# A change to a kernel

A Trainium2 kernel in Tile for eight cores. Each change is traced through the code before it is run; then its result is given, and at the end why.

## The inputs

From the reference program:

~~~python
kernel_name = 'mk_adj_preln_d2_adj_512_a17071'
~~~

The reference program's inputs, by name, type and shape, before any split over the cores:

~~~text
x: bfloat16 [32, 512, 512]
adj: bfloat16 [512, 512]
L0_gnn_Wq: bfloat16 [512, 512]
L0_gnn_bq: bfloat16 [512]
L0_gnn_Wk: bfloat16 [512, 512]
L0_gnn_bk: bfloat16 [512]
L0_gnn_Wv: bfloat16 [512, 512]
L0_gnn_bv: bfloat16 [512]
L1_gnn_weight: bfloat16 [512, 512]
L1_gnn_bias: bfloat16 [512]
~~~

## The kernel

This version passes the check below.

~~~python
from concourse import mybir
import concourse.bass as bass
from concourse import replica_groups as rg
from concourse.masks import make_identity
ACT = mybir.ActivationFunctionType
ALU = mybir.AluOpType
F32 = mybir.dt.float32
BF16 = mybir.dt.bfloat16
NB = 4
T = 4
D = 512
H = 8
HD = 64
VW = HD + 1
EPS = 1e-5
def input_shard_spec():
    return {"x": (("core_a", "core_b", "hbm"), None, None)}
def kernel(tc, ins, outs):
    nc = tc.nc
    out = outs[0]
    x = ins["x"]
    from contextlib import ExitStack
    with ExitStack() as st:
        const = st.enter_context(tc.tile_pool(name="const", bufs=1))
        work = st.enter_context(tc.tile_pool(name="work", bufs=2))
        small = st.enter_context(tc.tile_pool(name="small", bufs=4))
        psS = st.enter_context(tc.tile_pool(name="psS", bufs=2, space=bass.MemoryType.PSUM))
        psV = st.enter_context(tc.tile_pool(name="psV", bufs=1, space=bass.MemoryType.PSUM))
        psG = st.enter_context(tc.tile_pool(name="psG", bufs=3, space=bass.MemoryType.PSUM))
        xs = [const.tile([128, T, D], BF16, name=f"x{b}") for b in range(NB)]
        xv = [x[b].rearrange("(p i) d -> p i d", p=128) for b in range(NB)]
        wq = const.tile([128, 4, D], BF16, name="wq")
        wk = const.tile([128, 4, D], BF16, name="wk")
        wv = const.tile([128, 4, D], BF16, name="wv")
        wl = const.tile([128, 4, D], BF16, name="wl")
        adj = const.tile([128, T, D], BF16, name="adj")
        bqk = const.tile([128, 2, 4], BF16, name="bqk")
        bv = const.tile([128, D], BF16, name="bv")
        bl = const.tile([128, D], BF16, name="bl")
        wview = lambda k: ins[k].rearrange("(c p) o -> p c o", p=128)
        for i in range(T):
            eng = nc.sync if i % 2 == 0 else nc.scalar
            eng.dma_start(out=xs[0][:, i, :], in_=xv[0][:, i, :])
        nc.sync.dma_start(out=wq[:], in_=wview("L0_gnn_Wq"))
        nc.scalar.dma_start(out=wk[:], in_=wview("L0_gnn_Wk"))
        with nc.allow_non_contiguous_dma("per-partition biases"):
            nc.sync.dma_start(out=bqk[:, 0, :], in_=ins["L0_gnn_bq"].rearrange("(c p) -> p c", p=128))
            nc.sync.dma_start(out=bqk[:, 1, :], in_=ins["L0_gnn_bk"].rearrange("(c p) -> p c", p=128))
        nc.sync.dma_start(out=adj[:], in_=ins["adj"].rearrange("(p i) m -> p i m", p=128))
        nc.sync.dma_start(out=wv[:], in_=wview("L0_gnn_Wv"))
        nc.sync.dma_start(out=bv[:], in_=ins["L0_gnn_bv"][:].partition_broadcast(128))
        nc.sync.dma_start(out=xs[1][:], in_=xv[1])
        nc.sync.dma_start(out=wl[:], in_=wview("L1_gnn_weight"))
        nc.sync.dma_start(out=bl[:], in_=ins["L1_gnn_bias"][:].partition_broadcast(128))
        nc.sync.dma_start(out=xs[2][:], in_=xv[2])
        nc.sync.dma_start(out=xs[3][:], in_=xv[3])
        ident = const.tile([128, 128], BF16, name="ident")
        make_identity(nc, ident[:])
        mhalf = const.tile([128, 4], F32, name="mhalf")
        nc.gpsimd.memset(mhalf[:], -0.5)
        vaug = [const.tile([128, T, H, VW], BF16, name=f"vaug{k}") for k in range(2)]
        for k in range(2):
            nc.gpsimd.memset(vaug[k][:, :, :, HD:VW], 1.0)
        adjT = const.tile([128, T, D], BF16, name="adjT")
        maskT = const.tile([128, T, D], BF16, name="maskT")
        dis = const.tile([128, T], F32, name="dis")
        rcp_all = const.tile([128, NB, T, H], F32, name="rcp_all")
        def stats(src, i, mv):
            st6 = small.tile([128, 6], F32, name="st6", bufs=8)
            nc.vector.bn_stats(st6[:], src[:, i, :])
            nc.vector.bn_aggr(mv[:, i, :], st6[:])
        def rsqrt(mv, rstd, sl):
            ve = small.tile([128, T], F32, name="ve")
            n = sl.stop - sl.start
            nc.vector.tensor_scalar(ve[:, 0:n], mv[:, sl, 1], EPS, None, op0=ALU.add)
            nc.gpsimd.tensor_tensor(rstd[:, sl], ve[:, 0:n], mhalf[:, 0:n], op=ALU.pow)
        hTs, QTs, KTs, x2s = {}, {}, {}, {}
        xns, ln1s = {}, {}
        def ln1_stats(b, i):
            if i == 0:
                ln1s[b] = (small.tile([128, T, 2], F32, name="mv1"), small.tile([128, T], F32, name="rstd1"))
                xns[b] = work.tile([128, T, D], BF16, name="xn")
            stats(xs[b], i, ln1s[b][0])
        def ln1_rsqrt(b, i0, i1):
            rsqrt(*ln1s[b], slice(i0, i1))
        def ln1_apply(b, i):
            mv, rstd = ln1s[b]
            nc.vector.tensor_scalar(xns[b][:, i, :], xs[b][:, i, :], mv[:, i, 0:1], rstd[:, i:i + 1],
                                    op0=ALU.subtract, op1=ALU.mult)
        def transp(b, half):
            if half == 0:
                hTs[b] = work.tile([128, 4, D], BF16, name="hT")
            ps = psG.tile([128, 2, D], BF16, name="psg")
            for c in range(2):
                for i in range(T):
                    dt = 2 * half + c
                    nc.tensor.transpose(ps[:, c, i * 128:(i + 1) * 128], xns[b][:, i, dt * 128:(dt + 1) * 128], ident[:])
            nc.scalar.activation(hTs[b][:, 2 * half:2 * half + 2, :], ps[:], ACT.Relu)
        def proj_qk(b, p, which):
            dst = QTs if which == 0 else KTs
            if p == 0:
                dst[b] = work.tile([128, 4, D], BF16, name="QT" if which == 0 else "KT")
            w = wq if which == 0 else wk
            ps = psG.tile([128, D], F32, name="psg")
            for c in range(4):
                nc.tensor.matmul(ps[:], w[:, c, p * 128:(p + 1) * 128], hTs[b][:, c, :], start=c == 0, stop=c == 3)
            if which == 0 or p % 2 == 0:
                nc.scalar.activation(dst[b][:, p, :], ps[:], ACT.Identity, bias=bqk[:, which, p:p + 1])
            else:
                nc.vector.tensor_scalar(dst[b][:, p, :], ps[:], bqk[:, 1, p:p + 1], None, op0=ALU.add)
        def proj_v(b, j):
            ps = psG.tile([128, D], F32, name="psg")
            for c in range(4):
                nc.tensor.matmul(ps[:], hTs[b][:, c, j * 128:(j + 1) * 128], wv[:, c, :], start=c == 0, stop=c == 3)
            nc.scalar.copy(vaug[b % 2][:, j, :, 0:HD], ps[:].rearrange("p (h d) -> p h d", h=H))
        ws = {}
        def scores(b, p, g):
            if g == 0:
                ws[b, p] = work.tile([128, T, 2, D], BF16, name="w")
            w = ws[b, p]
            tiles = []
            for jj in range(2):
                j = 2 * g + jj
                ps = psS.tile([128, 2, D], F32, name="pss")
                for hh in range(2):
                    r = slice(64 * hh, 64 * hh + 64)
                    nc.tensor.matmul(ps[:, hh, :], KTs[b][r, p, j * 128:(j + 1) * 128], QTs[b][r, p, :], start=True, stop=True)
                tiles.append((j, ps))
            for j, ps in tiles:
                nc.scalar.activation(w[:, j, :, :], ps[:], ACT.Exp, scale=0.125)
        def masks(b, p, g):
            w = ws[b, p]
            for j in range(2 * g, 2 * g + 2):
                nc.vector.tensor_tensor(w[:, j, :, :], w[:, j, :, :],
                                        maskT[:, j, :].unsqueeze(1).to_broadcast([128, 2, D]), op=ALU.mult)
        def attend(b, p, half):
            if p == 0 and half == 0:
                x2s[b] = work.tile([128, T, D], BF16, name="x2", bufs=3)
            w = ws[b, p]
            ps = psV.tile([128, 2, 2, VW], F32, name="psv")
            for ii in range(2):
                i = 2 * half + ii
                for hh in range(2):
                    for j in range(T):
                        nc.tensor.matmul(ps[:, ii, hh, :], w[:, j, hh, i * 128:(i + 1) * 128],
                                         vaug[b % 2][:, j, 2 * p + hh, :], start=j == 0, stop=j == T - 1)
            rc = rcp_all[:, b, 2 * half:2 * half + 2, 2 * p:2 * p + 2]
            nc.vector.reciprocal(rc, ps[:, :, :, HD])
            o = x2s[b][:, 2 * half:2 * half + 2, p * 128:(p + 1) * 128].rearrange("p i (h d) -> p i h d", h=2)
            nc.vector.tensor_tensor(o, ps[:, :, :, 0:HD], rc.unsqueeze(3).to_broadcast([128, 2, 2, HD]), op=ALU.mult)
        xb1s, h2s, aTs = {}, {}, {}
        def resid1(b):
            xb1 = work.tile([128, T, D], BF16, name="xb1")
            nc.gpsimd.tensor_tensor(xb1[:], xs[b][:], bv[:].unsqueeze(1).to_broadcast([128, T, D]), op=ALU.add)
            xb1s[b] = xb1
        ln2s = {}
        def ln2_stats(b, i):
            if i == 0:
                ln2s[b] = (small.tile([128, T, 2], F32, name="mv2"), small.tile([128, T], F32, name="rstd2"),
                           small.tile([128, T], F32, name="nmr"))
                h2s[b] = work.tile([128, T, D], BF16, name="h2")
            x2 = x2s[b]
            nc.vector.tensor_tensor(x2[:, i, :], x2[:, i, :], xb1s[b][:, i, :], op=ALU.add)
            stats(x2, i, ln2s[b][0])
        def ln2_rsqrt(b, i0, i1):
            rsqrt(ln2s[b][0], ln2s[b][1], slice(i0, i1))
        def ln2_apply(b, i0, i1):
            mv, rstd, nmr = ln2s[b]
            sl = slice(i0, i1)
            nc.vector.scalar_tensor_tensor(nmr[:, sl], mv[:, sl, 0], -1.0, rstd[:, sl], op0=ALU.mult, op1=ALU.mult)
            for i in range(i0, i1):
                nc.scalar.activation(h2s[b][:, i, :], x2s[b][:, i, :], ACT.Relu, bias=nmr[:, i:i + 1], scale=rstd[:, i:i + 1])
        def ln2_bias(b):
            nc.gpsimd.tensor_tensor(x2s[b][:], x2s[b][:], bl[:].unsqueeze(1).to_broadcast([128, T, D]), op=ALU.add)
        def agg(b, c):
            if c == 0:
                aTs[b] = work.tile([128, 4, D], BF16, name="aT")
            ps = psG.tile([128, D], F32, name="psg")
            for m in range(T):
                nc.tensor.matmul(ps[:], h2s[b][:, m, c * 128:(c + 1) * 128], adjT[:, m, :], start=m == 0, stop=m == T - 1)
            nc.scalar.copy(aTs[b][:, c, :], ps[:])
        def agg_cols(b, i):
            if i == 0:
                aTs[b] = work.tile([128, 4, D], BF16, name="aT")
            ps = psG.tile([128, 4, 128], F32, name="psg")
            for c in range(4):
                for m in range(T):
                    nc.tensor.matmul(ps[:, c, :], h2s[b][:, m, c * 128:(c + 1) * 128], adjT[:, m, i * 128:(i + 1) * 128],
                                     start=m == 0, stop=m == T - 1)
            nc.scalar.copy(aTs[b][:, :, i * 128:(i + 1) * 128], ps[:])
        outs_sb = {}
        def outp(b, i):
            if i == 0:
                outs_sb[b] = work.tile([128, T, D], BF16, name="osb", bufs=2)
            ps = psG.tile([128, D], F32, name="psg")
            for c in range(4):
                nc.tensor.matmul(ps[:], aTs[b][:, c, i * 128:(i + 1) * 128], wl[:, c, :], start=c == 0, stop=c == 3)
            nc.vector.scalar_tensor_tensor(outs_sb[b][:, i, :], ps[:], dis[:, i:i + 1], x2s[b][:, i, :],
                                           op0=ALU.mult, op1=ALU.add)
        ov = out.rearrange("(r b) (p i) d -> b p r i d", r=8, p=128)
        recv_pool = st.enter_context(tc.tile_pool(name="recv", bufs=1))
        dram_pool = st.enter_context(tc.tile_pool(name="recvd", bufs=1, space=bass.MemoryType.DRAM))
        last = recv_pool.tile([128, 7, T, D], BF16, name="last")
        early = [dram_pool.tile([7, 128, T * D], BF16, name=f"early{b}") for b in range(NB - 1)]
        CH = 4
        cc = st.enter_context(tc.collective(replica_groups=[list(range(8))], sems=NB - 1 + CH,
                                            shared_outs=[last[:]] + [e[:] for e in early]))
        def send(b, piece=None):
            osb = outs_sb[b]
            if piece is None:
                sl = slice(0, T)
                sem = cc.sems[b]
            else:
                sl = slice(piece * T // CH, (piece + 1) * T // CH)
                sem = cc.sems[NB - 1 + piece]
            nc.sync.dma_start(out=ov[b][:, 0, sl, :], in_=osb[:, sl, :])
            for arm in tc.SwitchCoreId([mybir.EngineType.Pool, mybir.EngineType.SP], n=128):
                base = arm.logical - arm.logical % 8
                phys = [rg.logical_to_physical_core_id(base + r, arm.node_id_4) for r in range(8)]
                r = arm.logical % 8
                if r:
                    to = rg.CoreAddress.from_physical(phys[0])
                    mask = rg.get_dma_mask_from_physical(phys[r], phys[0])
                    if piece is None:
                        dst = early[b][r - 1]
                        src = osb[:].rearrange("p i d -> p (i d)")
                    else:
                        dst, src = last[:, r - 1, sl, :], osb[:, sl, :]
                    cc.remote_dma(dst, src, remote_sem=sem, pid=to.pnc, routing_id=to.rid, dma_engine_mask=mask)
                else:
                    total = sum(bin(rg.get_dma_mask_from_physical(phys[q], phys[0])).count("1") for q in range(1, 8))
                    got = early[b][:] if piece is None else last[:]
                    if b == 0:
                        cc.wait_entry_barrier(synchronizes=[got])
                    cc.wait_inc(sem, total, acquire=[got])
                    if piece is None:
                        dst = out.rearrange("(r b) (p i) d -> b r p (i d)", r=8, p=128)[b][1:8]
                        nc.sync.dma_start(out=dst, in_=got)
                    else:
                        nc.sync.dma_start(out=ov[b][:, 1:8, sl, :], in_=last[:, :, sl, :])
        deg = small.tile([128, T], F32, name="deg")
        pos = small.tile([128, T], F32, name="pos")
        def adj_transp(half):
            ps = psG.tile([128, 2, D], BF16, name="psg")
            cols = adj[:].rearrange("p i (q j) -> p i q j", j=T)
            for c in range(2):
                j = 2 * half + c
                for i in range(T):
                    nc.tensor.transpose(ps[:, c, i * 128:(i + 1) * 128], cols[:, i, :, j], ident[:])
            sl = slice(2 * half, 2 * half + 2)
            nc.scalar.copy(adjT[:, sl, :], ps[:])
            nc.vector.tensor_scalar(maskT[:, sl, :], adjT[:, sl, :], 0.0, None, op0=ALU.not_equal)
        def degrees():
            nc.vector.tensor_reduce(deg[:], adj[:], axis=mybir.AxisListType.X, op=ALU.add)
            nc.vector.tensor_scalar(pos[:], deg[:], 0.0, None, op0=ALU.is_gt)
            nc.vector.tensor_scalar(deg[:], deg[:], 1e-30, None, op0=ALU.max)
            nc.gpsimd.tensor_tensor(dis[:], deg[:], mhalf[:], op=ALU.pow)
        def adj_scale():
            nc.vector.tensor_tensor(dis[:], dis[:], pos[:], op=ALU.mult)
            for j in range(T):
                nc.vector.tensor_scalar(adjT[:, j, :], adjT[:, j, :], dis[:, j:j + 1], None, op0=ALU.mult)
        def p_pieces(b):
            qk = lambda p: [lambda: proj_qk(b, p, 0), lambda: proj_qk(b, p, 1)]
            tr = [lambda: transp(b, 0), lambda: transp(b, 1)]
            v = [lambda j=j: proj_v(b, j) for j in range(T)]
            if b == 0:
                return tr + qk(0) + v + qk(1) + qk(2) + qk(3)
            return tr + qk(0) + qk(1) + v + qk(2) + qk(3)
        def l_pieces(b):
            r = [lambda c=c: agg(b, c) for c in range(4)]
            return r + [lambda i=i: outp(b, i) for i in range(3)] + [lambda: (outp(b, 3), send(b))]
        def v_pieces(b):
            v = {s: [] for s in range(8)}
            if b == 0:
                v[0] += [lambda i=i: ln1_stats(1, i) for i in range(2)]
                v[1] += [lambda i=i: ln1_stats(1, i) for i in range(2, T)] + [lambda: ln1_rsqrt(1, 0, T)]
                v[2] += [lambda i=i: ln1_apply(1, i) for i in range(T)]
                v[3] += [degrees]
                v[6] += [adj_scale]
            else:
                v[1] += [lambda i=i: ln2_stats(b - 1, i) for i in range(2)] + [lambda: ln2_rsqrt(b - 1, 0, 2)]
                v[2] += [lambda i=i: ln2_stats(b - 1, i) for i in range(2, T)] + [lambda: ln2_rsqrt(b - 1, 2, T)]
                v[2] += [lambda: ln2_apply(b - 1, 0, 2)]
                v[3] += [lambda: ln2_apply(b - 1, 2, T), lambda: ln2_bias(b - 1)]
            if b + 2 < NB:
                v[4] += [lambda i=i: ln1_stats(b + 2, i) for i in range(2)]
                v[5] += [lambda i=i: ln1_stats(b + 2, i) for i in range(2, T)] + [lambda: ln1_rsqrt(b + 2, 0, T)]
                v[6] += [lambda i=i: ln1_apply(b + 2, i) for i in range(2)]
                v[7] += [lambda i=i: ln1_apply(b + 2, i) for i in range(2, T)]
            v[5] += [lambda: resid1(b)]
            return v
        ET = mybir.EngineType
        with tc.manual_schedule(engines={ET.PE, ET.DVE, ET.Activation, ET.Pool, ET.SP}):
            for i in range(3):
                ln1_stats(0, i)
                ln1_rsqrt(0, i, i + 1)
            ln1_apply(0, 0)
            ln1_stats(0, 3)
            ln1_rsqrt(0, 3, 4)
            for i in range(1, T):
                ln1_apply(0, i)
            first = p_pieces(0)
            for f in first[:4]:
                f()
            adj_transp(0)
            adj_transp(1)
            lag = []
            for b in range(NB):
                P = p_pieces(b + 1) if b + 1 < NB else []
                L = l_pieces(b - 1) if b > 0 else []
                late = []
                if b == 0:
                    q = first[4:] + P
                    plan = [q[3 * s:3 * s + 3] for s in range(8)]
                elif b < NB - 1:
                    plan = [P[0:3], P[3:6], P[6:9], P[9:12], P[12:13] + L[0:2], P[13:14] + L[2:4], L[4:6], L[6:8]]
                else:
                    plan = [[], [], [], [None, None] + L[0:1], L[1:3], L[3:5], L[5:6], L[6:7]]
                    late = L[7:8]
                V = v_pieces(b)
                for s in range(8):
                    p, g = s // 2, s % 2
                    scores(b, p, g)
                    for f in plan[s][:2]:
                        f and f()
                    for f in V[s]:
                        f()
                    masks(b, p, g)
                    for f in plan[s][2:]:
                        f()
                    lag.append((b, p, g))
                    if len(lag) > 2:
                        attend(*lag.pop(0))
            for f in late:
                f()
            for half in range(2):
                b = NB - 1
                attend(b, 3, half)
                for i in range(2 * half, 2 * half + 2):
                    ln2_stats(b, i)
                ln2_rsqrt(b, 2 * half, 2 * half + 2)
            for half in range(2):
                ln2_apply(b, 2 * half, 2 * half + 2)
            ln2_bias(b)
            agg_cols(b, 0)
            for i in range(1, T):
                agg_cols(b, i)
                outp(b, i - 1)
                send(b, i - 1)
            outp(b, T - 1)
            send(b, T - 1)
~~~

## The check

Each version is built for the chip and then run in the instruction-level simulator with its race detector on. The run must end, and the outputs must be finite and agree with the reference within bounds. A version can fail by a data race, a semaphore race, a deadlock, NaN or inf, wrong values, a read of memory that it has not written, or a refusal by the build. The simulator fills memory that was never written with NaN and refuses most reads of bytes that still belong to an earlier tile. Tile gives a tile its slot at its first write; tiles of one tag take their slots in the order in which the code first writes them, while other ready work may be reordered; a deadlock over slots is found when the kernel is built.

## Change 1, to the kernel above

~~~diff
--- before.py
+++ after.py
@@ -198,21 +198,19 @@
             nc.vector.scalar_tensor_tensor(outs_sb[b][:, i, :], ps[:], dis[:, i:i + 1], x2s[b][:, i, :],
                                            op0=ALU.mult, op1=ALU.add)
         ov = out.rearrange("(r b) (p i) d -> b p r i d", r=8, p=128)
+        ovr = out.rearrange("(r b) (p i) d -> b r p i d", r=8, p=128)
         recv_pool = st.enter_context(tc.tile_pool(name="recv", bufs=1))
         dram_pool = st.enter_context(tc.tile_pool(name="recvd", bufs=1, space=bass.MemoryType.DRAM))
         last = recv_pool.tile([128, 7, T, D], BF16, name="last")
-        early = [dram_pool.tile([7, 128, T * D], BF16, name=f"early{b}") for b in range(NB - 1)]
-        CH = 4
-        cc = st.enter_context(tc.collective(replica_groups=[list(range(8))], sems=NB - 1 + CH,
+        early = [dram_pool.tile([7, 128, T, D], BF16, name=f"early{b}") for b in range(NB - 1)]
+        PIECES = [1, 1, 2, 4]
+        cc = st.enter_context(tc.collective(replica_groups=[list(range(8))], sems=sum(PIECES),
                                             shared_outs=[last[:]] + [e[:] for e in early]))
-        def send(b, piece=None):
+        def send(b, piece):
             osb = outs_sb[b]
-            if piece is None:
-                sl = slice(0, T)
-                sem = cc.sems[b]
-            else:
-                sl = slice(piece * T // CH, (piece + 1) * T // CH)
-                sem = cc.sems[NB - 1 + piece]
+            n = T // PIECES[b]
+            sl = slice(piece * n, (piece + 1) * n)
+            sem = cc.sems[sum(PIECES[:b]) + piece]
             nc.sync.dma_start(out=ov[b][:, 0, sl, :], in_=osb[:, sl, :])
             for arm in tc.SwitchCoreId([mybir.EngineType.Pool, mybir.EngineType.SP], n=128):
                 base = arm.logical - arm.logical % 8
@@ -221,23 +219,18 @@
                 if r:
                     to = rg.CoreAddress.from_physical(phys[0])
                     mask = rg.get_dma_mask_from_physical(phys[r], phys[0])
-                    if piece is None:
-                        dst = early[b][r - 1]
-                        src = osb[:].rearrange("p i d -> p (i d)")
-                    else:
-                        dst, src = last[:, r - 1, sl, :], osb[:, sl, :]
-                    cc.remote_dma(dst, src, remote_sem=sem, pid=to.pnc, routing_id=to.rid, dma_engine_mask=mask)
+                    dst = last[:, r - 1, sl, :] if b == NB - 1 else early[b][r - 1][:, sl, :]
+                    cc.remote_dma(dst, osb[:, sl, :], remote_sem=sem, pid=to.pnc, routing_id=to.rid, dma_engine_mask=mask)
                 else:
                     total = sum(bin(rg.get_dma_mask_from_physical(phys[q], phys[0])).count("1") for q in range(1, 8))
-                    got = early[b][:] if piece is None else last[:]
-                    if b == 0:
+                    got = last[:] if b == NB - 1 else early[b][:]
+                    if piece == 0 and b == 0:
                         cc.wait_entry_barrier(synchronizes=[got])
                     cc.wait_inc(sem, total, acquire=[got])
-                    if piece is None:
-                        dst = out.rearrange("(r b) (p i) d -> b r p (i d)", r=8, p=128)[b][1:8]
-                        nc.sync.dma_start(out=dst, in_=got)
+                    if b == NB - 1:
+                        nc.sync.dma_start(out=ov[b][:, 1:8, sl, :], in_=last[:, :, sl, :])
                     else:
-                        nc.sync.dma_start(out=ov[b][:, 1:8, sl, :], in_=last[:, :, sl, :])
+                        nc.sync.dma_start(out=ovr[b][1:8, :, sl, :], in_=early[b][:, :, sl, :])
         deg = small.tile([128, T], F32, name="deg")
         pos = small.tile([128, T], F32, name="pos")
         def adj_transp(half):
@@ -259,6 +252,7 @@
             nc.vector.tensor_tensor(dis[:], dis[:], pos[:], op=ALU.mult)
             for j in range(T):
                 nc.vector.tensor_scalar(adjT[:, j, :], adjT[:, j, :], dis[:, j:j + 1], None, op0=ALU.mult)
+        NS = 8 * NB
         def p_pieces(b):
             qk = lambda p: [lambda: proj_qk(b, p, 0), lambda: proj_qk(b, p, 1)]
             tr = [lambda: transp(b, 0), lambda: transp(b, 1)]
@@ -268,27 +262,38 @@
             return tr + qk(0) + qk(1) + v + qk(2) + qk(3)
         def l_pieces(b):
             r = [lambda c=c: agg(b, c) for c in range(4)]
-            return r + [lambda i=i: outp(b, i) for i in range(3)] + [lambda: (outp(b, 3), send(b))]
-        def v_pieces(b):
-            v = {s: [] for s in range(8)}
-            if b == 0:
-                v[0] += [lambda i=i: ln1_stats(1, i) for i in range(2)]
-                v[1] += [lambda i=i: ln1_stats(1, i) for i in range(2, T)] + [lambda: ln1_rsqrt(1, 0, T)]
-                v[2] += [lambda i=i: ln1_apply(1, i) for i in range(T)]
-                v[3] += [degrees]
-                v[6] += [adj_scale]
-            else:
-                v[1] += [lambda i=i: ln2_stats(b - 1, i) for i in range(2)] + [lambda: ln2_rsqrt(b - 1, 0, 2)]
-                v[2] += [lambda i=i: ln2_stats(b - 1, i) for i in range(2, T)] + [lambda: ln2_rsqrt(b - 1, 2, T)]
-                v[2] += [lambda: ln2_apply(b - 1, 0, 2)]
-                v[3] += [lambda: ln2_apply(b - 1, 2, T), lambda: ln2_bias(b - 1)]
-            if b + 2 < NB:
-                v[4] += [lambda i=i: ln1_stats(b + 2, i) for i in range(2)]
-                v[5] += [lambda i=i: ln1_stats(b + 2, i) for i in range(2, T)] + [lambda: ln1_rsqrt(b + 2, 0, T)]
-                v[6] += [lambda i=i: ln1_apply(b + 2, i) for i in range(2)]
-                v[7] += [lambda i=i: ln1_apply(b + 2, i) for i in range(2, T)]
-            v[5] += [lambda: resid1(b)]
-            return v
+            if b == NB - 2:
+                return r + [lambda: outp(b, 0), lambda: (outp(b, 1), send(b, 0)),
+                            lambda: outp(b, 2), lambda: (outp(b, 3), send(b, 1))]
+            return r + [lambda i=i: outp(b, i) for i in range(3)] + [lambda: (outp(b, 3), send(b, 0))]
+        P = [p_pieces(b) for b in range(NB)]
+        L = [l_pieces(b) for b in range(NB - 1)]
+        fill = P[0][4:] + P[1] + P[2][:6] + L[0] + P[2][6:]
+        fill += P[3][:6] + L[1][:6] + P[3][6:10] + L[1][6:] + P[3][10:]
+        NF = len(fill)
+        plan = [fill[NF * k // 28:NF * (k + 1) // 28] for k in range(28)]
+        plan += [L[2][0:2], L[2][2:4], L[2][4:5], L[2][5:6]]
+        V = {k: [] for k in range(NS)}
+        def put_ln1(b, k, step):
+            for n in range(2):
+                V[k + n * step] += [lambda i=i: ln1_stats(b, i) for i in range(2 * n, 2 * n + 2)]
+            V[k + step] += [lambda: ln1_rsqrt(b, 0, T)]
+            for n in range(2):
+                V[k + (1 + n) * step + 1 - n] += [lambda i=i: ln1_apply(b, i) for i in range(2 * n, 2 * n + 2)]
+        def put_ln2(b, k):
+            V[k + 1] += [lambda i=i: ln2_stats(b, i) for i in range(2)] + [lambda: ln2_rsqrt(b, 0, 2)]
+            V[k + 2] += [lambda i=i: ln2_stats(b, i) for i in range(2, T)] + [lambda: ln2_rsqrt(b, 2, T)]
+            V[k + 2] += [lambda: ln2_apply(b, 0, 2)]
+            V[k + 3] += [lambda: ln2_apply(b, 2, T), lambda: ln2_bias(b)]
+        put_ln1(1, 0, 1)
+        V[5] += [degrees]
+        V[7] += [adj_scale]
+        put_ln1(2, 4, 2)
+        put_ln1(3, 13, 1)
+        for b in range(NB - 1):
+            put_ln2(b, 8 * b + 8)
+        for b in range(NB):
+            V[8 * b + 5] += [lambda b=b: resid1(b)]
         ET = mybir.EngineType
         with tc.manual_schedule(engines={ET.PE, ET.DVE, ET.Activation, ET.Pool, ET.SP}):
             for i in range(3):
@@ -299,46 +304,31 @@
             ln1_rsqrt(0, 3, 4)
             for i in range(1, T):
                 ln1_apply(0, i)
-            first = p_pieces(0)
-            for f in first[:4]:
+            for f in P[0][:4]:
                 f()
             adj_transp(0)
             adj_transp(1)
-            lag = []
-            for b in range(NB):
-                P = p_pieces(b + 1) if b + 1 < NB else []
-                L = l_pieces(b - 1) if b > 0 else []
-                late = []
-                if b == 0:
-                    q = first[4:] + P
-                    plan = [q[3 * s:3 * s + 3] for s in range(8)]
-                elif b < NB - 1:
-                    plan = [P[0:3], P[3:6], P[6:9], P[9:12], P[12:13] + L[0:2], P[13:14] + L[2:4], L[4:6], L[6:8]]
-                else:
-                    plan = [[], [], [], [None, None] + L[0:1], L[1:3], L[3:5], L[5:6], L[6:7]]
-                    late = L[7:8]
-                V = v_pieces(b)
-                for s in range(8):
-                    p, g = s // 2, s % 2
-                    scores(b, p, g)
-                    for f in plan[s][:2]:
-                        f and f()
-                    for f in V[s]:
-                        f()
-                    masks(b, p, g)
-                    for f in plan[s][2:]:
-                        f()
-                    lag.append((b, p, g))
-                    if len(lag) > 2:
-                        attend(*lag.pop(0))
-            for f in late:
-                f()
+            for k in range(NS):
+                sl = (k // 8, k % 8 // 2, k % 2)
+                scores(*sl)
+                for f in plan[k][:2]:
+                    f()
+                for f in V[k]:
+                    f()
+                masks(*sl)
+                for f in plan[k][2:]:
+                    f()
+                if k >= 2:
+                    attend((k - 2) // 8, k % 8 // 2 - 1 & 3, k % 2)
+            b = NB - 1
             for half in range(2):
-                b = NB - 1
                 attend(b, 3, half)
                 for i in range(2 * half, 2 * half + 2):
                     ln2_stats(b, i)
                 ln2_rsqrt(b, 2 * half, 2 * half + 2)
+                if half == 0:
+                    for f in L[2][6:]:
+                        f()
             for half in range(2):
                 ln2_apply(b, 2 * half, 2 * half + 2)
             ln2_bias(b)
~~~

### Trace

1. The hunks, in the diff's order.
 - A DRAM view `ovr` is added. `early` tiles become `[7, 128, T, D]`. `PIECES = [1, 1, 2, 4]` gives `sums=8` semaphores, against 7 before.
 - `send(b, piece)` computes `n`, `sl` and the semaphore index from `PIECES`. The source and destination of `remote_dma` become sliced 3-D patterns, and the entry barrier is taken for `piece == 0 and b == 0`.
 - `NS = 8 * NB` is added.
 - `l_pieces` sends twice for batch 2. `v_pieces` is replaced by `put_ln1`, `put_ln2` and direct entries in `V`.
 - One flat `fill` list is cut into 28 plan slots, and `plan[28:32]` is written out.
 - The nested batch loop becomes `for k in range(NS)`, with `attend` indices computed from `k`. `L[2][6:]` moves into the tail.
 - Among the tags touched by the new order are QT, KT, hT, xn, w, x2, psg, aT and osb.

2. Semaphore indices. `sum(PIECES[:b]) + piece` gives 0 for b=0, 1 for b=1, 2 and 3 for b=2, and 4..7 for b=3. All eight are distinct and below 8. ("sums=8" in step 1 should read `sems=8`.) Each index has one wait per run, and every sender targets the same one, so no two pieces share a count.

3. Slices. For b=2, n=2 and `sl` is 0:2 then 2:4. `early[2][r - 1][:, 0:2, :]` is [128, 2, 512], and so is `osb[:, 0:2, :]`. The output side, `ovr[b][1:8, :, sl, :]`, is [7, 128, 2, 512], equal to `early[b][:, :, sl, :]`. The shapes agree. `send(2, 0)` follows `outp(2, 1)`, so rows 0 and 1 of `osb` have been written.

4. Length of `fill`. `p_pieces` has 2 + 2 + 4 + 2 + 2 + 2 = 14 entries and `l_pieces` has 8. `P[0][4:]` is 10, `P[1]` is 14, `P[2][:6]` is 6, `L[0]` is 8 and `P[2][6:]` is 8, making 46. Then 6 + 6 + 4 + 2 + 4 = 22, so NF = 68. Slot k takes `fill[68k//28 : 68(k+1)//28]`. The bounds are 0, 2, 4, 7, 9, 12, 14, 17, 19 for k = 0..8.

5. First trips of the loop. `p_pieces(0)` is `tr + qk(0) + v + qk(1) + qk(2) + qk(3)`. `for f in P[0][:4]` runs both transposes and `proj_qk(0, 0, 0)`, `proj_qk(0, 0, 1)`. So `fill[0:4]` is `proj_v(0, 0..3)`, and `fill[4]`, `fill[5]` are `proj_qk(0, 1, 0)` and `proj_qk(0, 1, 1)`.
 - k=0: scores(0, 0, 0); plan is `fill[0:2]`, proj_v 0 and 1.
 - k=1: scores(0, 0, 1); plan is `fill[2:4]`, proj_v 2 and 3.
 - k=2: `sl = (0, 1, 0)`; `scores(0, 1, 0)` is called first, and only then `plan[2]` = `fill[4:7]`.

6. Does anything write pair 1 of Q and K before k=2? `scores` reads `KTs[b][r, p, j * 128:(j + 1) * 128]` and `QTs[b][r, p, :]` with p=1. The only writer is `proj_qk(0, 1, which)`, through `dst[b][:, p, :]`. Its calls are `fill[4]` and `fill[5]`, both after `scores(*sl)` in trip k=2. Before that trip `proj_qk` has run for p=0 only, so the slices `[:, 1, :]` of the first QT and KT tiles have had no write. The old plan gave three entries per slot: `q[0:3]` and `q[3:6]` covered both p=1 projections before s=2. The new cut gives two, two, three.

7. Could Tile put the projections ahead of those matmuls? The loop stands under `manual_schedule` naming PE, DVE and Activation, which suggests written order on those engines. Apart from that, dependencies are tracked from the access history in trace order: a read traced before a write makes the later write wait for the read, and never the read for the write. The four matmuls of `scores(0, 1, 0)` therefore take bytes that no instruction has filled. These are the first QT and KT tiles, so no earlier tile of the tag has left data in the slots. The tile handles exist, since p=0 allocated them, so Python raises no KeyError.

8. What follows from that read. Per the check, such bytes are filled with NaN. They would pass through the matmul, `ACT.Exp`, the mask multiply and `attend` into batch 0. The read itself comes earlier, at the PE.

9. Remaining pairs of batch 0. `scores(0, 2, 0)` at k=4 needs `fill[6:8]`, and the end of k=3 is 9. `scores(0, 3, 0)` at k=6 needs `fill[8:10]`, and the end of k=5 is 14. Both are in time. The k=3 scores follow `plan[2]`, so pair 1 exists by then; only k=2 is early.

10. Later batches, middle and last trips.
 - Batch 1: qk(0) is `fill[12:14]`, done by k=5, against use at k=8.
 - Batch 2: qk(2) is `fill[42:44]`, done by k=19 (end 48), against k=20.
 - Batch 3: `P[3][:6]` is `fill[46:52]`, done by k=21, against k=24. `P[3][10:]` ends at 68 with k=27, against k=28.
 - proj_v(3) is `fill[58:62]`, placed at k=24 and 25. The last attend reading `vaug[1]` for batch 1 is at k=17, and the first for batch 3 is at k=26.

11. Layer norm placement. `put_ln1(1, 0, 1)` applies in V[2], and the transposes `fill[10:12]` fall in k=4. `put_ln1(2, 4, 2)` applies in V[7] and V[8], before `fill[24:26]` at k=10. `put_ln1(3, 13, 1)` applies in V[15], before `fill[46]` at k=19. `put_ln2(0, 8)` uses V[9..11]; attend(0, 3, 0) is at k=8 and (0, 3, 1) at k=9, with rows 2 and 3 first read in V[10]. `L[0]` starts at `fill[30]`, k=12, after V[11] and after `adj_scale` in V[7].

12. The attend index. `k % 8 // 2 - 1 & 3` parses as `((k % 8) // 2 - 1) & 3`. It gives 0 at k=2, 3 at k=8 with batch 0, and 2 at k=31; the tail then takes (3, 3, 0) and (3, 3, 1). The pairs match the old lag of two.

13. Weighing. The communication changes, the later projections and the layer-norm slots hold up. The fault at k=2 does not depend on timing: `scores(0, 1, 0)` precedes the only writes of the pair-1 slices of QT and KT. It occurs on every core, early in the run. The forecast is a failure by reading never-written SBUF, with NaN in the output as its second face if the read itself is let through.

Verdict before the run: it reads memory that it has not written, or goes out of bounds (chance of passing: 3 in 100).

### Result

The version read memory that it had not written, or went out of bounds.

~~~text
concourse.bass_interp.WorkerFailure: Worker process crashed during simulation: 1 (exit code 1), 2 (exit code 1), 3 (exit code 1), 4 (exit code 1), 5 (exit code 1), 6 (exit code 1), 7 (exit code 1), 8 (exit code 1)
Worker 1 raised RuntimeError: Attempt to read data for sbuf tensor KT_230 (id: 42) accessed memory that's uninitialized
(The other workers' errors are in this exception's `raised`, and on stderr.)
~~~

## Trying a fix

Step 6 found this: `KT_230` is batch 0's KT tile, whose pair 1 `scores(0, 1, 0)` reads at k=2 before `fill[4:6]` writes it. Both projections must run by k=1; batch 0's special order, v before `qk(1)`, prevents that under the new cut.

~~~diff
--- before.py
+++ after.py
@@ -258,6 +258,4 @@
             tr = [lambda: transp(b, 0), lambda: transp(b, 1)]
             v = [lambda j=j: proj_v(b, j) for j in range(T)]
-            if b == 0:
-                return tr + qk(0) + v + qk(1) + qk(2) + qk(3)
             return tr + qk(0) + qk(1) + v + qk(2) + qk(3)
         def l_pieces(b):
~~~

Pair 1 of Q and K now comes in `fill[0:2]`, at k=0. The last two `proj_v` calls fall in `plan[2][:2]`, still ahead of `attend(0, 0, 0)` at the end of k=2. NF stays 68, so all later bounds hold, and tile reuse keeps two-batch gaps. What remains is risk hidden by the early stop: the two-piece receive of `early[2]` and its sliced remote copies. Its slices are disjoint and its semaphores distinct, so a pass is expected. Chance of passing: 88 in 100.

The patched version passed the check.

The run confirms that the uninitialized read is gone and that the whole version passes; it was not run on a chip. The patch cures the fault. It gives up batch 0's own order, in which all four `proj_v` calls came before `qk(1)`; the flat `fill` and its even cut stay. Cutting the first slots of `plan` larger would be another place to mend. The two-piece receive was tested only with the rest of the change.

## Why change 1 failed

The rule is the code's: both projections of a pair must be written before the first `scores` of that pair, and `scores(*sl)` opens its trip, ahead of `plan[k][:2]`. In the passing kernel, `q[3:6]` at s=1 held both projections of pair 1, so batch 0's later place for `qk(1)` did no harm.

On a chip (not run) the order would be wrong too: the matmul would take whatever SBUF held as K and Q of that pair.

The trace in hindsight. Step 6 decided it, resting on the bounds in step 4. Steps 4, 5, 6, 9, 10, 11 and 12 hold on a recount. In step 1, "`sums=8`" is false, the code's word being `sems=sum(PIECES)`; step 2 corrects it. Step 7 opened with a guess that `manual_schedule` "suggests written order"; its argument from trace order did not need it. Step 8's NaN path was not run, because the read was refused first. The patched version keeps the semaphores, slices and `put_ln1`/`put_ln2` lines unchanged and passes, so these are sound under the check.

To carry over. When a hand-placed schedule is replaced by an even cut of one flat list, compute for each consumer the slot in which its producer lands, starting with the first few slots. Then go on to the last: here the lead failed at k=2, and it was only one slot for `fill[7]` (k=3, used at k=4) and for `fill[65]` (k=27, used at k=28).
